# A change to a kernel

A Trainium2 kernel in Tile for eight cores. Each change is traced through the code before it is run; then its result is given, and at the end why.

## The inputs

From the reference program:

~~~python
kernel_name = 'mk_hybrid_d1_jaxref_r8_379b2b'
~~~

The reference program's inputs, by name, type and shape, before any split over the cores:

~~~text
L0_attn_a_x: bfloat16 [4, 512, 128]
L0_attn_a_Wq: bfloat16 [128, 128]
L0_attn_a_Wk: bfloat16 [128, 128]
L0_attn_a_Wv: bfloat16 [128, 128]
L0_attn_a_Wo: bfloat16 [128, 128]
L0_attn_a_bo: bfloat16 [128]
L0_attn_b_A: bfloat16 [256, 16]
L0_attn_b_Bm: bfloat16 [256, 16]
L0_attn_b_Cm: bfloat16 [16, 256]
L0_attn_b_Dv: bfloat16 [256]
L0_attn_b_W_dt: bfloat16 [256, 1]
L0_attn_b_conv_w: bfloat16 [256, 1, 3]
L0_attn_b_W_in: bfloat16 [512, 128]
L0_attn_b_W_out: bfloat16 [128, 256]
L0_ffn_Wg: bfloat16 [8, 128]
L0_ffn_bg: bfloat16 [8]
L0_ffn_bias: bfloat16 [8]
L0_ffn_W1: bfloat16 [8, 512, 128]
L0_ffn_b1: bfloat16 [8, 512]
L0_ffn_W2: bfloat16 [8, 128, 512]
L0_ffn_b2: bfloat16 [8, 128]
L0_ffn_Ws1: bfloat16 [512, 128]
L0_ffn_bs1: bfloat16 [512]
L0_ffn_Ws2: bfloat16 [128, 512]
L0_ffn_bs2: bfloat16 [128]
~~~

## The kernel

This version passes the check below. Parts that the changes do not touch are left out, as marked.

~~~python
import ml_dtypes
import numpy as np
from concourse import bass, mybir
from concourse.kernels.custom_comms.operand import DstId, remote_transfer
from concourse.libnrt import (
    PhysicalAddress,
    get_dma_mask_from_physical,
    logical_to_physical_core_id,
)
BF = mybir.dt.bfloat16
F32 = mybir.dt.float32
AF = mybir.ActivationFunctionType
OP = mybir.AluOpType
AX = mybir.AxisListType
EPS = 1e-5
THR = 1.0
K_ID, K_NEG, K_HM, K_DM, K_N = 0, 128, 256, 272, 288
C_I0, C_I1, C_COS1, C_SIN1, C_N1 = 0, 128, 256, 768, 1280
D_COS2, D_SIN2, D_SOB, D_SPA, D_SOA, D_SPB, D_SIG, D_N2 = 0, 384, 768, 770, 772, 774, 776, 784
SLOTS = ((3, 1), (0, 1), (2, 0), (3, 2), (1, 0))
def input_shard_spec():
    return {"L0_attn_a_x": (("core_a", "core_b"), None, None)}
# ... lines 23 to 31 left out
    c2 = np.zeros((2, 128, D_N2), np.float32)
# ... lines 33 to 36 left out
        def table(fn, slots):
            pos = np.concatenate([SLOTS[i][s] * 128 + np.arange(128, dtype=np.float32) for i in slots])
            return fn(pos[None, :] * inv[(np.arange(128) % 8) // 2][:, None])
# ... lines 40 to 55 left out
def send_arms(tc):
    for arm in tc.SwitchCoreId([mybir.EngineType.Pool], n=512):
        rank = arm.logical % 8
        base = arm.logical - rank
        def to(r, base=base, arm=arm):
            dst = logical_to_physical_core_id(base + r, arm.node_id_4, trn_type="TRN2")
            pa = PhysicalAddress.from_phys(dst)
            src = logical_to_physical_core_id(arm.logical, arm.node_id_4, trn_type="TRN2")
            mask = get_dma_mask_from_physical(src, dst)
            return DstId(rid=pa.rid, pnc=pa.pnc), [1 << b for b in range(16) if mask >> b & 1]
        yield rank, to
def kernel(tc, ins, outs):
# ... lines 68 to 70 left out
    P = lambda n: ins["L0_attn_a_" + n]
    S = lambda n: ins["L0_attn_b_" + n]
# ... lines 73 to 77 left out
    ydr = nc.dram_tensor("ydr", [4, 512, 128], BF)
    V, A, G, T, SP = nc.vector, nc.scalar, nc.gpsimd, nc.tensor, nc.sync
# ... lines 80 to 88 left out
    ):
        cnt = [0]
        def big():
            cnt[0] += 1
            return pbig.tile([128, 1024], F32, name=f"big{cnt[0]}", tag="big")
        def sm(j, dt=F32):
            cnt[0] += 1
            return (psa, psb)[j].tile([128, 512 if dt == F32 else 1024], dt, name=f"s{cnt[0]}", tag=f"s{j}")
        def W(shape, dt, name):
            return wp.tile(shape, dt, name=name)
        def mm(o, l, r, st=True, sp=True):
            return T.matmul(o, lhsT=l, rhs=r, start=st, stop=sp, skip_group_check=True)
        xb = W([128, 4, 128], BF, "xb")
        kc = W([128, K_N], BF, "kc")
        c1 = W([128, C_N1], BF, "c1")
        c2 = W([128, D_N2], BF, "c2")
# ... lines 105 to 134 left out
        A.dma_start(out=c1[:], in_=kc1[bass.ds(s_ * 128, 128), :])
        A.preload_act_table(AF.Exp)
        A.dma_start(out=c2[:], in_=kc2[bass.ds(s_ * 128, 128), :])
        G.dma_start(out=kc[:], in_=kc0[:, :])
        boB = W([128, 128], BF, "boB")
        G.dma_start(out=boB[:], in_=P("bo")[:].partition_broadcast(128))
        Wgn = W([8, 128], BF, "Wgn")
        G.dma_start(out=Wgn[:], in_=Fi("Wg")[:, :])
        gb = W([8, 2], BF, "gb")
        G.dma_start(out=gb[:, 0:1], in_=Fi("bg")[:].unsqueeze(1))
        G.dma_start(out=gb[:, 1:2], in_=Fi("bias")[:].unsqueeze(1))
        mhalf = W([128, 4], F32, "mhalf")
        V.memset(mhalf[:], -0.5)
        wz = W([128, 512], BF, "wz")
        V.memset(wz[:], 0.0)
        warm = sm(1)
        def keep_warm(n):
            for _ in range(n):
                mm(warm[:], wz[:, 0:128], wz[:])
# ... lines 154 to 160 left out
        QA = W([128, 16, 256], BF, "QA")
        QB = W([128, 16, 128], BF, "QB")
        KL = W([128, 256], BF, "KL")
        KH = W([128, 2, 256], BF, "KH")
# ... lines 165 to 168 left out
        A.copy(out=QA[0:64, 8:16, :], in_=wz[0:64, 0:256].unsqueeze(1).to_broadcast([64, 8, 256]))
# ... lines 170 to 173 left out
        A.activation(out=gsq[:], in_=gram[:, 0:256], func=AF.Square)
        A.copy(out=QB[0:64, 8:16, :], in_=wz[0:64, 0:128].unsqueeze(1).to_broadcast([64, 8, 128]))
        def stats(src, nb, tag):
            st = tp.tile([128, nb, 6], F32, name=f"st{tag}", tag=f"st{nb}")
            mv = tp.tile([128, nb, 2], F32, name=f"mv{tag}", tag=f"mv{nb}")
            rs = tp.tile([128, nb], F32, name=f"rs{tag}", tag=f"rs{nb}")
            for j in range(nb):
                V.bn_stats(out=st[:, j, :], in_=src[:, j, :])
            for j in range(nb):
                V.bn_aggr(out=mv[:, j, :], in_=st[:, j, :])
            V.tensor_scalar(out=rs[:], in0=mv[:, :, 1], scalar1=EPS, scalar2=None, op0=OP.add)
            G.tensor_tensor(out=rs[:], in0=rs[:], in1=mhalf[:, 0:nb], op=OP.pow)
            return mv, rs
        def normed(dst, src, mv, rs, j):
            return V.tensor_scalar(
                out=dst, in0=src, scalar1=mv[:, j, 0:1], scalar2=rs[:, j : j + 1], op0=OP.subtract, op1=OP.mult
            )
        ident = kc[:, K_ID : K_ID + 128]
        lo = stats(xb[:, 0:2, :], 2, "a0")
        hi = stats(xb[:, 2:4, :], 2, "a1")
        HM = W([128, 16, 128], BF, "HM")
        G.tensor_copy(out=HM[:], in_=kc[:, K_HM : K_HM + 16].unsqueeze(2).to_broadcast([128, 16, 128]))
        AB = W([128, 2, 2, 16], BF, "AB")
        G.dma_start(out=AB[:, 0], in_=S("A")[:, :].rearrange("(a p) n -> p a n", p=128))
        G.dma_start(out=AB[:, 1], in_=S("Bm")[:, :].rearrange("(a p) n -> p a n", p=128))
        Wdt = W([128, 2, 2], BF, "Wdt")
        G.dma_start(out=Wdt[:, 0, :], in_=S("W_dt")[:, :].rearrange("(a p) o -> p (a o)", p=128))
        G.dma_start(out=Wdt[:, 1, :], in_=S("Dv")[:].rearrange("(a p) -> p a", p=128))
# ... lines 202 to 207 left out
        G.dma_start(out=DvB[:], in_=S("Dv")[:].partition_broadcast(128))
        Winn = W([128, 2, 128], BF, "Winn")
        G.dma_start(out=Winn[:], in_=S("W_in")[256:512, :].rearrange("(a p) d -> p a d", p=128))
        xh = W([128, 4, 128], BF, "xh")
        def norm_in(*blocks):
            for b in blocks:
                normed(xh[:, b, :], xb[:, b, :], *(lo, hi)[b // 2], b % 2)
        norm_in(0, 1)
        wR = W([128, 2, 64, 2], BF, "wR")
        wv = wT[:, 0:2, :].rearrange("p w (i two) -> p w i two", two=2)
        V.tensor_scalar(out=wR[:, :, :, 0], in0=wv[:, :, :, 1], scalar1=-1.0, scalar2=None, op0=OP.mult)
        V.tensor_copy(out=wR[:, :, :, 1], in_=wv[:, :, :, 0])
        norm_in(3, 2)
        wq, wk = wT[:, 0, :], wT[:, 1, :]
        wqr, wkr = (wR[:, i].rearrange("p i t -> p (i t)") for i in range(2))
        sg = W([128, 2], F32, "sg")
        V.tensor_copy(out=sg[:], in_=c2[:, D_SIG : D_SIG + 2])
        for i in range(2):
            V.tensor_copy(out=Va[:, 3 + i, :, 8:9], in_=sg[:, i : i + 1].unsqueeze(1).to_broadcast([128, 16, 1]))
        Fq = sm(1)
        for i in range(2):
            mm(Fq[:, i * 16 : (i + 1) * 16], gsq[:, i * 128 : (i + 1) * 128], kc[:, K_HM : K_HM + 16], i == 0, True)
        ones = W([128, 1], BF, "ones")
        V.memset(ones[:], 1.0)
# ... lines 232 to 234 left out
        safe = W([1, 1], mybir.dt.int32, "safe")
        xs1 = big()
        xs2 = sm(0)
        for i in (1, 0, 2, 3, 4):
            o = xs1[:, i * 128 : (i + 1) * 128] if i < 3 else xs2[:, (i - 3) * 128 : (i - 2) * 128]
            b0, b1 = SLOTS[i]
            mm(o, xh[:, b0, :], c1[:, C_I0 : C_I0 + 128], True, False)
            mm(o, xh[:, b1, :], c1[:, C_I1 : C_I1 + 128], False, True)
        V.tensor_tensor(
            out=Fm[:], in0=Fq[:, 0:32].rearrange("p (i h) -> p i h", i=2),
            in1=kc[:, K_HM : K_HM + 16].unsqueeze(1).to_broadcast([128, 2, 16]), op=OP.mult,
        )
        Ft = sm(1)
        mm(Ft[0:1, 0:32], ones[:], Fm[:].rearrange("p i h -> p (i h)"))
        xT1 = W([128, 384], BF, "xT1")
        xT2 = W([128, 256], BF, "xT2")
        A.copy(out=xT1[:], in_=xs1[:, 0:384])
        V.tensor_copy(out=xT2[:], in_=xs2[:, 0:256])
        V.tensor_copy(out=Fs[:], in_=Ft[0:1, 0:32])
        V.scalar_tensor_tensor(
            out=ok[:], in0=Fs[:, 0:16], scalar=(16.0 / 70.0) ** 4, in1=Fs[:, 16:32], op0=OP.mult, op1=OP.mult
        )
        V.tensor_scalar(out=ok[:], in0=ok[:], scalar1=THR, scalar2=None, op0=OP.is_le)
        V.tensor_reduce(out=safe[:], in_=ok[:], axis=AX.X, op=OP.min)
        qk1 = W([128, 512], BF, "qk1")
        q2 = W([128, 128], BF, "q2")
        pr1, pm1, pq2 = sm(1), big(), big()
        for pp, a, b in ((pr1, wqr, wkr), (pm1, wq, wk)):
            mm(pp[:, 0:256], a, xT1[:, 0:256])
            mm(pp[:, 256:512], b, xT1[:, 128:384])
        for o, a, b in ((0, wqr, wkr), (512, wq, wk)):
            mm(pq2[:, o : o + 128], a, xT2[:, 0:128])
            mm(pq2[:, o + 128 : o + 384], b, xT2[:, 0:256])
        vp = sm(0)
        for i, xv in enumerate((xT1[:, 128:256], xT1[:, 256:384], xT2[:, 0:128], xT2[:, 128:256])):
            mm(vp[:, i * 128 : (i + 1) * 128], xv, wT[:, 2, :])
        vh = lambda i: vp[:, i * 128 : (i + 1) * 128].rearrange("p (h d) -> p h d", h=16)
        r1 = [W([128, 512], BF, f"r1{i}") for i in range(3)]
        r2 = [W([128, 384], BF, f"r2{i}") for i in range(4)]
        A.copy(out=r1[0][:], in_=pr1[:])
        V.tensor_tensor(out=r1[1][:], in0=pm1[:, 0:512], in1=c1[:, C_COS1 : C_COS1 + 512], op=OP.mult)
# ... lines 276 to 279 left out
        V.tensor_tensor(out=r1[2][:], in0=r1[0][:], in1=c1[:, C_SIN1 : C_SIN1 + 512], op=OP.mult)
        V.tensor_tensor(out=qk1[:], in0=r1[1][:], in1=r1[2][:], op=OP.add)
        A.copy(out=r2[0][:], in_=pq2[:, 0:384])
        A.copy(out=r2[1][:], in_=pq2[:, 512:896])
        G.tensor_copy(out=KH[:, 0, :], in_=qk1[:, 256:512])
        def rope2():
            V.tensor_tensor(out=r2[2][:], in0=r2[0][:], in1=c2[:, D_SIN2 : D_SIN2 + 384], op=OP.mult)
            V.tensor_tensor(out=r2[3][:], in0=r2[1][:], in1=c2[:, D_COS2 : D_COS2 + 384], op=OP.mult)
            V.tensor_tensor(out=q2[:], in0=r2[2][:, 0:128], in1=r2[3][:, 0:128], op=OP.add)
            V.tensor_tensor(out=KL[0:64, :], in0=r2[2][0:64, 128:384], in1=r2[3][0:64, 128:384], op=OP.add)
            V.tensor_tensor(out=KH[64:128, 1, :], in0=r2[2][64:128, 128:384], in1=r2[3][64:128, 128:384], op=OP.add)
        def half(h0):
            return slice(0, 64) if h0 < 8 else slice(64, 128)
        def maskA(h0, n):
            r = half(h0)
            V.tensor_tensor(
                out=QA[r, h0 : h0 + n, :].rearrange("p h (b c) -> p h b c", b=2),
                in0=qk1[r, 0:256].rearrange("p (b c) -> p b c", b=2).unsqueeze(1).to_broadcast([64, n, 2, 128]),
                in1=HM[r, h0 : h0 + n, :].unsqueeze(2).to_broadcast([64, n, 2, 128]),
                op=OP.mult,
            )
        def maskB(h0, n):
            r = half(h0)
            V.tensor_tensor(
                out=QB[r, h0 : h0 + n, :], in0=q2[r, :].unsqueeze(1).to_broadcast([64, n, 128]),
                in1=HM[r, h0 : h0 + n, :], op=OP.mult,
            )
# ... lines 307 to 312 left out
        def softexp(sp, name):
            pT = pp_.tile([128, 8, 128], BF, name=name, tag="pT")
            A.activation(out=pT[:].rearrange("p u c -> p (u c)"), in_=sp[:], func=AF.Exp, scale=0.125)
            return pT
        def scoresA(g):
            sp = big()
            for i in range(4):
                h = 4 * g + i
                kk = keys[h // 8]
                mm(sp[:, i * 256 : i * 256 + 128], kk[K_A], QA[:, h, 128:256], True, False)
                mm(sp[:, i * 256 : i * 256 + 128], ident, neg, False, True)
                mm(sp[:, i * 256 + 128 : i * 256 + 256], kk[K_O2], QA[:, h, 0:128])
            return sp
        def valuesA(g, pT):
            for i in range(4):
                h = 4 * g + i
                mm(oA[:, :, h, :], pT[:, 2 * i + 1, :], Va[:, 3:5, h, :], g == 0 and i == 0, False)
                mm(oA[:, 0, h, :], pT[:, 2 * i, :], Va[:, 0, h, :], False, True)
        keysB = (K_A, K_B, K_O1)
        def scoresB(g):
            sp = big()
            for i in range(8):
                h, k = divmod(8 * g + i, 3)
                mm(sp[:, i * 128 : (i + 1) * 128], keys[h // 8][keysB[k]], QB[:, h, :], True, k != 1)
                if k == 1:
                    mm(sp[:, i * 128 : (i + 1) * 128], ident, neg, False, True)
            return sp
        def valuesB(g, pT):
            for i in range(8):
                h, k = divmod(8 * g + i, 3)
                mm(oB[:, h, :], pT[:, i, :], Va[:, k, h, :], g == 0 and i == 0, k == 2)
# ... lines 344 to 348 left out
        def gate_weights():
            V.tensor_copy(out=gc[:], in_=Wgn[:, 0:1])
            V.tensor_scalar(out=Wg2[:], in0=Wgn[:], scalar1=gc[:], scalar2=None, op0=OP.subtract)
            V.tensor_tensor(out=Wg2[:, 0:1], in0=gb[:, 0:1], in1=gb[:, 1:2], op=OP.add)
            pt = sm(0, BF)
            T.transpose(out=pt[:, 0:8], in_=Wg2[:], identity=ident[0:8, 0:8])
            V.tensor_copy(out=WgT[:], in_=pt[:, 0:8])
        A.copy(out=Va[:, 0, :, 0:8], in_=vh(0))
        for i in range(2):
            A.activation(out=Va[:, 3 + i, :, 0:8], in_=vh(1), func=AF.Copy, scale=sg[:, i : i + 1])
        A.copy(out=Va[:, 1:3, :, 0:8], in_=vp[:, 256:512].rearrange("p (b h d) -> p b h d", b=2, h=16))
        def true_max():
            MA = W([128, 256], BF, "MA")
            MB = W([128, 512], BF, "MB")
# ... lines 363 to 366 left out
            maskB(8, 8)
            pt = sm(1, BF)
            T.transpose(out=pt[:, 0:128], in_=neg, identity=ident)
            V.memset(MB[:], 0.0)
            V.tensor_copy(out=MA[:, 0:128], in_=pt[:, 0:128])
            V.tensor_copy(out=MB[:, 256:384], in_=pt[:, 0:128])
            for o, c in ((MA, 1), (MB, 0)):
                V.tensor_scalar(
                    out=o[:, 128:256], in0=sg[:, c : c + 1].to_broadcast([128, 128]), scalar1=-80000.0, scalar2=None,
                    op0=OP.mult,
                )
            bt = big()
            mx = W([128, 3, 16], F32, "mx")
            for g in range(4):
                for i in range(4):
                    o = bt[:, i * 256 : (i + 1) * 256]
                    mm(o, QA[:, 4 * g + i, 128:256], qk1[:, 256:512], True, False)
                    mm(o, ident, MA[:], False, True)
                V.tensor_reduce(
                    out=mx[:, 0, 4 * g : 4 * g + 4], in_=bt[:].rearrange("p (i c) -> p i c", i=4), axis=AX.X, op=OP.max
                )
            for g in range(8):
                for i in range(2):
                    o = bt[:, i * 512 : (i + 1) * 512]
                    q = QB[:, 2 * g + i, :]
                    mm(o[:, 0:256], q, qk1[:, 256:512], True, False)
                    mm(o[:, 256:512], q, KL[:] if g < 4 else KH[:, 1, :], False, False)
                    mm(o, ident, MB[:], False, True)
                V.tensor_reduce(
                    out=mx[:, 1, 2 * g : 2 * g + 2], in_=bt[:].rearrange("p (i c) -> p i c", i=2), axis=AX.X, op=OP.max
                )
            V.tensor_scalar(out=mx[:, 2, :], in0=mx[:, 0, :], scalar1=sg[:, 0:1], scalar2=None, op0=OP.mult)
            V.scalar_tensor_tensor(
                out=mx[:, 2, :], in0=mx[:, 1, :], scalar=sg[:, 1:2], in1=mx[:, 2, :], op0=OP.mult, op1=OP.add
            )
            MT = W([128, 3, 128], BF, "MT")
            V.memset(MT[:], 0.0)
            for c, h in ((64, 0), (0, 8)):
                V.tensor_scalar(out=MT[:, :, c : c + 8], in0=mx[:, :, h : h + 8], scalar1=-1.0, scalar2=None, op0=OP.mult)
                V.scalar_tensor_tensor(
                    out=MT[:, :, c + 8 : c + 16], in0=mx[:, :, h : h + 8], scalar=-1.0, in1=MT[:, :, c : c + 8],
                    op0=OP.mult, op1=OP.subtract,
                )
            pt = sm(1, BF)
            for i in range(3):
                T.transpose(out=pt[:, i * 128 : (i + 1) * 128], in_=MT[:, i, :], identity=ident)
            for r, h in ((slice(64, 80), slice(0, 8)), (slice(0, 16), slice(8, 16))):
                for i, o in enumerate((QA[:, :, 128:256], QB[:, :, :], QA[:, :, 0:128])):
                    V.tensor_tensor(
                        out=o[r, h, :], in0=pt[r, i * 128 : (i + 1) * 128].unsqueeze(1).to_broadcast([16, 8, 128]),
                        in1=kc[r, K_DM + h.start : K_DM + h.stop].unsqueeze(2).to_broadcast([16, 8, 128]), op=OP.mult,
                    )
            V.memset(qk1[64:80, 256:512], 1.0)
# ... lines 420 to 431 left out
        maskB(8, 8)
        ovA = sm(0)
        oA = ovA[:, 0:288].rearrange("p (b h d) -> p b h d", b=2, h=16)
        ovB = sm(1)
        oB = ovB[:, 0:144].rearrange("p (h d) -> p h d", h=16)
        W1p = W([128, 9, 512], BF, "W1p")
# ... lines 438 to 441 left out
        def frames():
            for f in range(2):
                for j in range(2):
                    G.memset(xt[f][j][:, 0:1], 1.0)
                    G.memset(wr[f][j][:], 0.0)
                    G.memset(wr[f][j][:, 8:9], 1.0)
        def post_attn(j):
            rec = tp.tile([128, 16, 1], F32, name=f"rec{j}", tag="rec")
            at = tp.tile([128, 128], BF, name=f"at{j}", tag="at")
            if j == 0:
                o = oA[:, 0]
            else:
                tot = W([128, 16, 9], F32, "tot")
                V.tensor_tensor(out=tot[:], in0=oB, in1=obs[:], op=OP.add)
                o = tot[:]
            V.reciprocal(out=rec[:], in_=o[:, :, 8:9])
            V.tensor_tensor(
                out=at[:].rearrange("p (h d) -> p h d", h=16), in0=o[:, :, 0:8], in1=rec[:].to_broadcast([128, 16, 8]),
                op=OP.mult,
            )
            if j == 0:
                V.tensor_copy(out=obs[:], in_=oA[:, 1])
            yield
            pt = sm(j, BF)
            T.transpose(out=pt[:, 0:128], in_=at[:], identity=ident)
            atT = tp.tile([128, 128], BF, name=f"atT{j}", tag="atT")
            V.tensor_copy(out=atT[:], in_=pt[:, 0:128])
            yield
            po = sm(j)
            b0, b1 = SLOTS[3 if j else 1]
            mm(po[:, 0:128], c1[:, C_I0 : C_I0 + 128], xb[:, b0, :], True, False)
            mm(po[:, 0:128], c1[:, C_I1 : C_I1 + 128], xb[:, b1, :], False, False)
            mm(po[:, 0:128], atT[:], wT[:, 3, :], False, True)
            V.tensor_tensor(out=x1[:, j, :], in0=po[:, 0:128], in1=boB[:], op=OP.add)
        class FFN:
            def __init__(self, f, j, xin, xout):
                self.f, self.j, self.xin, self.xout = f, j, xin, xout
                self.tag = f"{f}{j}"
            def norm(self):
                f, j = self.f, self.j
                mv, rs = stats(self.xin[:, j : j + 1, :], 1, "f" + self.tag)
                yield
                normed(xt[f][j][:, 1:128], self.xin[:, j, 1:128], mv, rs, 0)
                yield
                pt = sm(j, BF)
                T.transpose(out=pt[:, 0:128], in_=xt[f][j][:], identity=ident)
                self.xT = W([128, 128], BF, f"xT{self.tag}")
                V.tensor_copy(out=self.xT[:], in_=pt[:, 0:128])
            def logits(self):
                j = self.j
                lg = sm(j)
                mm(lg[:, 0:8], self.xT[:], WgT[:])
                self.ls = tp.tile([128, 8], F32, name=f"ls{self.tag}", tag="ls")
                self.m8 = tp.tile([128, 8], F32, name=f"m8{self.tag}", tag="m8")
                V.tensor_copy(out=self.ls[:], in_=lg[:, 0:8])
                V.max(out=self.m8[:], in_=self.ls[:])
                self.hs = {}
            def gates(self):
                f, j = self.f, self.j
                th = tp.tile([128, 8], F32, name=f"th{self.tag}", tag="th")
                A.activation(out=th[:], in_=self.ls[:], func=AF.Tanh, scale=0.5)
                self.wf = W([128, 8], F32, f"wf{self.tag}")
                self.acc = W([128, 128], F32, f"acc{self.tag}")
                V.tensor_scalar(out=th[:], in0=th[:], scalar1=0.5, scalar2=0.5, op0=OP.mult, op1=OP.add)
                V.scalar_tensor_tensor(
                    out=self.wf[:], in0=self.ls[:], scalar=self.m8[:, 1:2], in1=th[:], op0=OP.is_ge, op1=OP.mult
                )
                V.tensor_copy(out=wr[f][j][:, 0:8], in_=self.wf[:])
            def gates_T(self):
                f, j = self.f, self.j
                pw = sm(j, BF)
                T.transpose(out=pw[:, 0:128], in_=wr[f][j][:], identity=ident)
                self.wrT = W([128, 128], BF, f"wrT{self.tag}")
                V.tensor_copy(out=self.wrT[:], in_=pw[:, 0:128])
            def up(self, g):
                hb = big()
                n = len(groups[g])
                for i, (e, t) in enumerate(groups[g]):
                    mm(hb[:, i * 128 : (i + 1) * 128], W1p[:, e, t * 128 : (t + 1) * 128], self.xT[:])
                ht = hp.tile([128, 8, 128], BF, name=f"h{self.tag}{g}", tag="h")
                A.activation(
                    out=ht[:, 0:n, :].rearrange("p i c -> p (i c)"), in_=hb[:, 0 : n * 128], func=AF.Gelu
                )
                for i, u in enumerate(groups[g]):
                    self.hs[u] = ht[:, i, :]
            def down(self, g):
                j = self.j
                for e in [e for e, t in groups[g] if t == 3]:
                    po = sm(j)
                    o = po[:, 0:128]
                    for t in range(4):
                        mm(o, self.hs[e, t], W2T[:, t, e, :], t == 0, t == 3 and e != 8)
                    if e == 8:
                        mm(o, self.wrT[:], b2z[:], False, True)
                        V.tensor_tensor(out=self.xout[:, j, :], in0=o, in1=self.acc[:], op=OP.add)
                    else:
                        V.scalar_tensor_tensor(
                            out=self.acc[:], in0=o, scalar=self.wf[:, e : e + 1],
                            in1=self.acc[:] if e else self.xin[:, j, :], op0=OP.mult, op1=OP.add,
                        )
        x2 = W([128, 2, 128], F32, "x2")
        x3 = W([128, 2, 128], F32, "x3")
        x4 = W([128, 2, 128], BF, "x4")
        f1 = [FFN(0, j, x1, x2) for j in range(2)]
        f2 = [FFN(1, j, x3, x4) for j in range(2)]
        def weights1():
            for a in range(9):
                V.tensor_tensor(out=W1p[:, a, :], in0=W1T[:, a, :], in1=w0[:, a, :], op=OP.subtract)
                if a == 2:
                    G.dma_start(
                        out=W1p[0:1, 0:3, :].rearrange("p e h -> p (e h)"),
                        in_=Fi("b1")[0:3, :].rearrange("e h -> (e h)").unsqueeze(0),
                    )
                elif a == 8:
                    G.dma_start(
                        out=W1p[0:1, 3:8, :].rearrange("p e h -> p (e h)"),
                        in_=Fi("b1")[3:8, :].rearrange("e h -> (e h)").unsqueeze(0),
                    )
                    G.dma_start(out=W1p[0:1, 8, :], in_=Fi("bs1")[:].unsqueeze(0))
                yield
        def chain(*gens):
            for g in gens:
                if callable(g):
                    g()
                    yield
                else:
                    yield from g
                    yield
        Wc = W([128, 4, 256], BF, "Wc")
        WoH = W([128, 2, 128], BF, "WoH")
        wm = W([128, 1], F32, "wm")
        Wa = W([128, 128], BF, "Wa")
        Wgm = W([128, 128], BF, "Wgm")
        M1 = W([128, 128], BF, "M1")
        CmO = W([128, 128], BF, "CmO")
        zt = W([128, 2, 128], BF, "zt")
        zT = W([128, 2, 130], BF, "zT")
        stt = W([16, 2, 128, 2], F32, "stt")
        mt = [W([128, 128], BF, f"mt{j}") for j in range(2)]
        EDG = [W([128, 128], BF, f"edg{j}") for j in range(2)]
        SPt = [W([16, 4], F32, f"spt{j}") for j in range(2)]
        zer = W([16, 128], F32, "zer")
        fill = W([128, 2048], BF, "fill")
        wmR = W([128, 128], BF, "wmR")
        def weights2():
            WdR = W([128, 2, 128], BF, "WdR")
            WdB = W([128, 2, 16], BF, "WdB")
            DvW = W([128, 2, 128], BF, "DvW")
            G.tensor_copy(out=WdR[:], in_=Wdt[:, 0, :].unsqueeze(2).to_broadcast([128, 2, 128]))
            G.tensor_tensor(
                out=WdB[:], in0=AB[:, 1, :, :], in1=Wdt[:, 0, :].unsqueeze(2).to_broadcast([128, 2, 16]), op=OP.mult
            )
            yield
            G.tensor_tensor(
                out=DvW[:], in0=Winn[:], in1=Wdt[:, 1, :].unsqueeze(2).to_broadcast([128, 2, 128]), op=OP.mult
            )
            G.memset(Wa[:], 0.0)
            G.memset(Wgm[:], 0.0)
            G.memset(CmO[:], 0.0)
            G.memset(zT[:], 0.0)
            yield
            for j in range(2):
                G.memset(mt[j][:], 0.0)
                G.memset(EDG[j][:], 0.0)
                G.memset(SPt[j][:], 0.0)
            G.memset(zer[:], 0.0)
            yield
            V.tensor_reduce(out=wm[:], in_=WinT[:, 256:512], axis=AX.X, op=OP.add)
            V.tensor_scalar(out=wm[:], in0=wm[:], scalar1=1.0 / 256, scalar2=None, op0=OP.mult)
            V.tensor_copy(out=wmR[:], in_=wm[:].to_broadcast([128, 128]))
            V.tensor_scalar(out=CmZ[0:16, 1, :], in0=CmZ[0:16, 0, :], scalar1=-1.0, scalar2=None, op0=OP.mult)
            V.tensor_scalar(out=WoH[:], in0=WoutT[:], scalar1=0.5, scalar2=None, op0=OP.mult)
            G.memset(fill[:], 0.0)
            for k in range(3):
                G.tensor_tensor(out=Wc[:, k, :], in0=WinT[:, 0:256], in1=cwB[:, :, k], op=OP.mult)
            yield
            pw = sm(0)
            for a in range(2):
                mm(pw[:, 0:16], WdR[:, a, :], AB[:, 0, a, :], a == 0, a == 1)
            for a in range(2):
                mm(pw[:, 16:32], Winn[:, a, :], WdB[:, a, :], a == 0, a == 1)
            for a in range(2):
                mm(pw[:, 128:256], DvW[:, a, :], WoutT[:, a, :], a == 0, a == 1)
            for a in range(2):
                mm(pw[0:16, 256:384], CmT[:, a, :], WoutT[:, a, :], a == 0, a == 1)
            yield
            V.tensor_scalar(out=Wa[:, 0:16], in0=pw[:, 0:16], scalar1=wm[:], scalar2=None, op0=OP.mult)
            V.tensor_copy(out=Wgm[:, 0:16], in_=pw[:, 16:32])
            yield
            V.tensor_copy(out=M1[:], in_=pw[:, 128:256])
            V.tensor_copy(out=CmO[0:16, :], in_=pw[0:16, 256:384])
            yield
            G.tensor_tensor(out=Wc[:, 3, :], in0=WinT[:, 256:512], in1=DvB[:], op=OP.mult)
            G.tensor_tensor(out=Wc[:, 1, :], in0=Wc[:, 1, :], in1=Wc[:, 3, :], op=OP.subtract)
            G.dma_start(
                out=ydr[:, :, :].rearrange("b (p c) d -> p b (c d)", p=128),
                in_=fill[:].rearrange("p (b c) -> p b c", b=4),
            )
        steps = [("A", g) for g in range(4)] + [("B", g) for g in range(6)]
        scores = lambda t: (scoresA if t[0] == "A" else scoresB)(t[1])
        side = chain(post_attn(0), f1[0].norm())
        wgen = weights1()
        def late_loads():
            yield
            yield
            G.dma_start(out=b2z[0:8, :], in_=Fi("b2")[:, :])
            G.dma_start(out=b2z[8:9, :], in_=Fi("bs2")[:].unsqueeze(0))
            G.dma_start(out=CmZ[0:16, 0, :], in_=S("Cm")[:, :])
        lw = late_loads()
        w2 = weights2()
        vals = lambda t, p: (valuesA if t[0] == "A" else valuesB)(t[1], p)
        prev = None
        for i, (blk, g) in enumerate(steps):
            pT = softexp(sp_next, f"pT{i}")
            if i + 1 < len(steps):
                sp_next = scores(steps[i + 1])
            if i == 1:
                frames()
            if i == 4:
                gate_weights()
            if prev:
                vals(*prev)
            prev = ((blk, g), pT)
            for _ in range({3: 3, 5: 2, 6: 2, 7: 2}.get(i, 0)):
                next(wgen, None)
            for _ in range({4: 1, 5: 1, 6: 2, 8: 1}.get(i, 0)):
                next(side, None)
            next(lw, None)
            if i in (3, 4, 5, 9):
                next(w2, None)
            if i == 8:
                for _ in side:
                    pass
                a_ = f1[0]
                a_.logits()
        for _ in wgen:
            pass
        A.preload_act_table(AF.Gelu)
        a_.gates()
        a_.up(0)
        next(w2)
        vals(*prev)
        zc = [zT[:, j, 1:129] for j in range(2)]
        def ssm_pre(j):
            mv, rs = stats(x2[:, j : j + 1, :], 1, f"s{j}")
            yield
            normed(zt[:, j, :], x2[:, j, :], mv, rs, 0)
            pt = sm(j, BF)
            T.transpose(out=pt[:, 0:128], in_=zt[:, j, :], identity=ident)
            V.tensor_copy(out=zc[j], in_=pt[:, 0:128])
            yield
            ap = sm(j)
            mm(ap[:, 0:128], Wa[:], zc[j])
            mm(ap[:, 128:256], wmR[:], zc[j])
            mm(ap[:, 256:384], Wgm[:], zc[j])
            dts = tp.tile([16, 128], F32, name=f"dts{j}", tag="dts")
            u = tp.tile([16, 128], F32, name=f"u{j}", tag="u")
            V.tensor_copy(out=dts[:], in_=ap[0:16, 128:256])
            V.tensor_tensor(out=u[:], in0=ap[0:16, 256:384], in1=dts[:], op=OP.mult)
            yield
            for k, d1, init in ((1, u, 0.0), (0, zer, 1.0)):
                V.tensor_tensor_scan(
                    out=stt[:, j, :, k], data0=ap[0:16, 0:128], data1=d1[:], initial=init, op0=OP.mult, op1=OP.add
                )
        def exchange(cc, j):
            for rank, to in send_arms(tc):
                d, e = to(rank ^ 1)
                me, f = to(rank)
                par = rank & 1
                sem = cc.sems[j].sem
                tr = [
                    remote_transfer(dst_ids=[d], dma_engine_mask=e[i], remote_sem=sem, src=src, dst=dst)
                    for i, (src, dst) in enumerate(
                        [(zt[0:1, j, :], EDG[j][0:1, :]), (zt[127:128, j, :], EDG[j][1:2, :])]
                    )
                ]
                so = 2 * par if j == 0 else 2 * (1 - par)
                for i, t in enumerate((d, me)):
                    m = sum([q for q in (e, f)[i] if q > e[1]][4 * i : 4 * i + 4])
                    tr.append(
                        remote_transfer(
                            dst_ids=[t], dma_engine_mask=m, remote_sem=sem, src=stt[:, j, 127, :],
                            dst=SPt[j][:, so : so + 2],
                        )
                    )
                cc.remote_dma_fused(tr)
            cc.wait_inc(cc.sems[j], 10, acquire=[EDG[j][:], SPt[j][:]])
        cr = W([16, 4], F32, "cr")
        car = W([16, 2], F32, "car")
        def carries():
            s0, s1 = sg[0:16, 0:1], sg[0:16, 1:2]
            c1_, P1, E1, P2, E2 = (SPt[0][:, 1:2], SPt[0][:, 2:3], SPt[0][:, 3:4], SPt[1][:, 0:1], SPt[1][:, 1:2])
            V.tensor_scalar(out=car[:, 0:1], in0=c1_, scalar1=s0, scalar2=None, op0=OP.mult)
            V.scalar_tensor_tensor(out=cr[:, 0:1], in0=c1_, scalar=P1, in1=E1, op0=OP.mult, op1=OP.add)
            yield
            V.scalar_tensor_tensor(out=cr[:, 1:2], in0=cr[:, 0:1], scalar=P2, in1=E2, op0=OP.mult, op1=OP.add)
            V.tensor_scalar(out=cr[:, 2:3], in0=cr[:, 1:2], scalar1=s1, scalar2=None, op0=OP.mult)
            V.scalar_tensor_tensor(out=car[:, 1:2], in0=cr[:, 0:1], scalar=s0, in1=cr[:, 2:3], op0=OP.mult, op1=OP.add)
        def ssm_main(j):
            yd = big()
            y, D = yd[:, 0:256], yd[:, 512:768]
            for e in range(2):
                es = slice(e * 128, (e + 1) * 128)
                mm(y[:, es], Wc[:, 3, es], zc[j], e == 0, False)
                mm(D[:, es], Wc[:, 0, es], zT[:, j, 0:128], e == 0, False)
                mm(D[:, es], Wc[:, 1, es], zc[j], False, False)
                mm(D[:, es], Wc[:, 2, es], zT[:, j, 2:130], False, False)
            return y, D
        def ssm_state(j):
            V.scalar_tensor_tensor(
                out=mt[j][0:16, :], in0=stt[:, j, :, 0], scalar=car[:, j : j + 1], in1=stt[:, j, :, 1], op0=OP.mult,
                op1=OP.add,
            )
        def ssm_post(j, y, D):
            for e in range(2):
                es = slice(e * 128, (e + 1) * 128)
                mm(y[:, es], CmZ[:, 0, es], mt[j][:], False, True)
            th = tp.tile([128, 256], F32, name=f"tg{j}", tag="tg")
            A.activation(out=th[:], in_=y, func=AF.Tanh, scale=0.5)
            for e in range(2):
                es = slice(e * 128, (e + 1) * 128)
                mm(D[:, es], CmZ[:, 1, es], mt[j][:], False, False)
            yield
            hp_ = sm(j)
            so, sp_ = (D_SOB, D_SPA) if j == 0 else (D_SOA, D_SPB)
            mm(hp_[:, 0:2], zt[:, 1 - j, :], c2[:, so : so + 2], True, False)
            mm(hp_[:, 0:2], EDG[j][:], c2[:, sp_ : sp_ + 2], False, True)
            hl = tp.tile([128, 2], BF, name=f"hl{j}", tag="hl")
            V.tensor_copy(out=hl[:], in_=hp_[:, 0:2])
            po = sm(j)
            o = po[:, 0:128]
            mm(o, zc[j], ident, True, False)
            mm(o, zc[j], M1[:], False, False)
            mm(o, mt[j][:], CmO[:], False, False)
            yield
            for e in range(2):
                es = slice(e * 128, (e + 1) * 128)
                mm(D[:, e * 128 : e * 128 + 1], Wc[:, 0, es], hl[:, 0:1], False, False)
                mm(D[:, e * 128 + 127 : e * 128 + 128], Wc[:, 2, es], hl[:, 1:2], False, e == 1)
            yield
            t = tp.tile([128, 256], BF, name=f"tz{j}", tag="tz")
            V.scalar_tensor_tensor(out=t[:], in0=th[:], scalar=1.0, in1=D, op0=OP.add, op1=OP.mult)
            yield
            for e in range(2):
                mm(o, t[:, e * 128 : (e + 1) * 128], WoH[:, e, :], False, e == 1)
            V.tensor_tensor(out=x3[:, j, :], in0=o, in1=x2[:, j, :], op=OP.add)
        def run(gen):
            for _ in gen:
                pass
        def weave(main, *sides):
            for i, m in enumerate(main):
                m()
                for sd, steps_ in sides:
                    for _ in range(steps_.get(i, 0)):
                        next(sd, None)
        side = chain(post_attn(1), f1[1].norm())
        up = lambda f, g: lambda: f.up(g)
        dn = lambda f, g: lambda: f.down(g)
        a_, b_ = f1
        next(side)
        weave(
            [up(a_, 1), dn(a_, 0), a_.gates_T, up(a_, 2), dn(a_, 1), up(a_, 3), dn(a_, 2), up(a_, 4)],
            (w2, {0: 1, 1: 1}),
            (side, {0: 1, 1: 1, 2: 1, 3: 1, 5: 1}),
        )
        run(w2)
        run(side)
        b_.logits()
        b_.gates()
        b_.up(0)
        a_.down(3)
        a_.down(4)
        b_.gates_T()
        shared = [EDG[0][:], EDG[1][:], SPt[0][:], SPt[1][:], ydr[:, :, :]]
        with tc.collective(replica_groups=[list(range(8))], shared_outs=shared, sems=4) as cc:
            side = ssm_pre(0)
            weave(
                [up(b_, 1), dn(b_, 0), up(b_, 2), dn(b_, 1), up(b_, 3), dn(b_, 2), up(b_, 4), dn(b_, 3)],
                (side, {0: 1, 1: 1, 3: 1, 5: 1}),
            )
            run(side)
            exchange(cc, 0)
            b_.down(4)
            yA, DA = ssm_main(0)
            sB = ssm_pre(1)
            next(sB)
            cg = carries()
            next(cg)
            ssm_state(0)
            post = ssm_post(0, yA, DA)
            next(post)
            next(sB)
            next(post)
            next(sB)
            next(post)
            next(post)
            run(sB)
            exchange(cc, 1)
            run(post)
            n0 = f2[0].norm()
            next(n0)
            yB, DB = ssm_main(1)
            run(cg)
            ssm_state(1)
            post = ssm_post(1, yB, DB)
            next(post)
            next(n0)
            next(post)
            run(n0)
            f2[0].logits()
            f2[0].gates()
            f2[0].up(0)
            next(post)
            next(post)
            side = chain(post, f2[1].norm())
            def send(j):
                for rank, to in send_arms(tc):
                    d, e = to(0)
                    b, s = divmod(rank, 2)
                    blk = 3 - s if j else s
                    cc.remote_dma_fused(
                        [
                            remote_transfer(
                                dst_ids=[d], dma_engine_mask=sum(e[:8]), remote_sem=cc.sems[2 + j].sem,
                                src=x4[:, j, :], dst=ydr[b, blk * 128 : blk * 128 + 128, :],
                            )
                        ]
                    )
                    if rank == 0:
                        cc.wait_inc(cc.sems[2 + j], 64, acquire=[ydr[:, :, :]])
                SP.dma_start(out=out[:, j * 256 : j * 256 + 256, :], in_=ydr[:, j * 256 : j * 256 + 256, :])
            a_, b_ = f2
            weave(
                [up(a_, 1), dn(a_, 0), a_.gates_T, up(a_, 2), dn(a_, 1), up(a_, 3), dn(a_, 2), up(a_, 4)],
                (side, {0: 1, 1: 1, 2: 1, 3: 1, 4: 1, 5: 1}),
            )
            run(side)
            b_.logits()
            b_.gates()
            b_.up(0)
            a_.down(3)
            a_.down(4)
            send(0)
            b_.gates_T()
            for g in range(1, 5):
                b_.up(g)
                b_.down(g - 1)
            b_.down(4)
            send(1)
~~~

## The check

Each version is built for the chip and then run in the instruction-level simulator with its race detector on. The run must end, and the outputs must be finite and agree with the reference within bounds. A version can fail by a data race, a semaphore race, a deadlock, NaN or inf, wrong values, a read of memory that it has not written, or a refusal by the build. The simulator fills memory that was never written with NaN and refuses most reads of bytes that still belong to an earlier tile. Tile gives a tile its slot at its first write; tiles of one tag take their slots in the order in which the code first writes them, while other ready work may be reordered; a deadlock over slots is found when the kernel is built.

## Change 1, to the kernel above

~~~diff
--- before.py
+++ after.py
@@ -496,10 +496,11 @@
                 V.tensor_copy(out=self.ls[:], in_=lg[:, 0:8])
                 V.max(out=self.m8[:], in_=self.ls[:])
                 self.hs = {}
+            def gates_a(self):
+                self.th = th = tp.tile([128, 8], F32, name=f"th{self.tag}", tag="th")
+                A.activation(out=th[:], in_=self.ls[:], func=AF.Tanh, scale=0.5)
             def gates(self):
-                f, j = self.f, self.j
-                th = tp.tile([128, 8], F32, name=f"th{self.tag}", tag="th")
-                A.activation(out=th[:], in_=self.ls[:], func=AF.Tanh, scale=0.5)
+                f, j, th = self.f, self.j, self.th
                 self.wf = W([128, 8], F32, f"wf{self.tag}")
                 self.acc = W([128, 128], F32, f"acc{self.tag}")
                 V.tensor_scalar(out=th[:], in0=th[:], scalar1=0.5, scalar2=0.5, op0=OP.mult, op1=OP.add)
@@ -657,7 +658,7 @@
                 sp_next = scores(steps[i + 1])
             if i == 1:
                 frames()
-            if i == 4:
+            if i == 3:
                 gate_weights()
             if prev:
                 vals(*prev)
@@ -677,9 +678,6 @@
         for _ in wgen:
             pass
         A.preload_act_table(AF.Gelu)
-        a_.gates()
-        a_.up(0)
-        next(w2)
         vals(*prev)
         zc = [zT[:, j, 1:129] for j in range(2)]
         def ssm_pre(j):
@@ -738,12 +736,12 @@
             V.tensor_scalar(out=cr[:, 2:3], in0=cr[:, 1:2], scalar1=s1, scalar2=None, op0=OP.mult)
             V.scalar_tensor_tensor(out=car[:, 1:2], in0=cr[:, 0:1], scalar=s0, in1=cr[:, 2:3], op0=OP.mult, op1=OP.add)
         def ssm_main(j):
-            yd = big()
-            y, D = yd[:, 0:256], yd[:, 512:768]
+            yd = sm(j)
+            y, D = yd[:, 0:256], yd[:, 256:512]
             for e in range(2):
                 es = slice(e * 128, (e + 1) * 128)
                 mm(y[:, es], Wc[:, 3, es], zc[j], e == 0, False)
-                mm(D[:, es], Wc[:, 0, es], zT[:, j, 0:128], e == 0, False)
+                mm(D[:, es], Wc[:, 0, es], zT[:, j, 0:128], False, False)
                 mm(D[:, es], Wc[:, 1, es], zc[j], False, False)
                 mm(D[:, es], Wc[:, 2, es], zT[:, j, 2:130], False, False)
             return y, D
@@ -756,21 +754,20 @@
             for e in range(2):
                 es = slice(e * 128, (e + 1) * 128)
                 mm(y[:, es], CmZ[:, 0, es], mt[j][:], False, True)
-            th = tp.tile([128, 256], F32, name=f"tg{j}", tag="tg")
-            A.activation(out=th[:], in_=y, func=AF.Tanh, scale=0.5)
             for e in range(2):
                 es = slice(e * 128, (e + 1) * 128)
                 mm(D[:, es], CmZ[:, 1, es], mt[j][:], False, False)
-            yield
-            hp_ = sm(j)
+            th = tp.tile([128, 256], F32, name=f"tg{j}", tag="tg")
+            A.activation(out=th[:], in_=y, func=AF.Tanh, scale=0.5)
+            yield
+            po = sm(j)
+            hp_, o = po[:, 128:130], po[:, 0:128]
             so, sp_ = (D_SOB, D_SPA) if j == 0 else (D_SOA, D_SPB)
-            mm(hp_[:, 0:2], zt[:, 1 - j, :], c2[:, so : so + 2], True, False)
-            mm(hp_[:, 0:2], EDG[j][:], c2[:, sp_ : sp_ + 2], False, True)
+            mm(hp_, zt[:, 1 - j, :], c2[:, so : so + 2], True, False)
+            mm(hp_, EDG[j][:], c2[:, sp_ : sp_ + 2], False, True)
             hl = tp.tile([128, 2], BF, name=f"hl{j}", tag="hl")
-            V.tensor_copy(out=hl[:], in_=hp_[:, 0:2])
-            po = sm(j)
-            o = po[:, 0:128]
-            mm(o, zc[j], ident, True, False)
+            V.tensor_copy(out=hl[:], in_=hp_)
+            mm(o, zc[j], ident, False, False)
             mm(o, zc[j], M1[:], False, False)
             mm(o, mt[j][:], CmO[:], False, False)
             yield
@@ -788,41 +785,54 @@
         def run(gen):
             for _ in gen:
                 pass
-        def weave(main, *sides):
-            for i, m in enumerate(main):
-                m()
-                for sd, steps_ in sides:
-                    for _ in range(steps_.get(i, 0)):
-                        next(sd, None)
+        a_, b_ = f1
         side = chain(post_attn(1), f1[1].norm())
-        up = lambda f, g: lambda: f.up(g)
-        dn = lambda f, g: lambda: f.down(g)
-        a_, b_ = f1
+        a_.gates_a()
+        a_.up(0)
         next(side)
-        weave(
-            [up(a_, 1), dn(a_, 0), a_.gates_T, up(a_, 2), dn(a_, 1), up(a_, 3), dn(a_, 2), up(a_, 4)],
-            (w2, {0: 1, 1: 1}),
-            (side, {0: 1, 1: 1, 2: 1, 3: 1, 5: 1}),
-        )
-        run(w2)
-        run(side)
+        a_.up(1)
+        next(side)
+        a_.gates()
+        next(side)
+        next(side)
+        a_.up(2)
+        a_.down(0)
+        a_.up(3)
+        next(side)
+        a_.down(1)
+        next(w2)
+        a_.up(4)
+        next(side)
         b_.logits()
+        b_.gates_a()
+        b_.up(0)
+        a_.down(2)
+        a_.gates_T()
+        a_.down(3)
+        next(w2)
+        a_.down(4)
         b_.gates()
-        b_.up(0)
-        a_.down(3)
-        a_.down(4)
-        b_.gates_T()
         shared = [EDG[0][:], EDG[1][:], SPt[0][:], SPt[1][:], ydr[:, :, :]]
         with tc.collective(replica_groups=[list(range(8))], shared_outs=shared, sems=4) as cc:
             side = ssm_pre(0)
-            weave(
-                [up(b_, 1), dn(b_, 0), up(b_, 2), dn(b_, 1), up(b_, 3), dn(b_, 2), up(b_, 4), dn(b_, 3)],
-                (side, {0: 1, 1: 1, 3: 1, 5: 1}),
-            )
+            next(side)
+            b_.up(1)
+            next(w2)
+            b_.down(0)
+            run(w2)
+            b_.up(2)
+            next(side)
+            b_.down(1)
+            b_.up(3)
+            next(side)
+            b_.down(2)
+            b_.up(4)
             run(side)
             exchange(cc, 0)
+            b_.gates_T()
+            yA, DA = ssm_main(0)
+            b_.down(3)
             b_.down(4)
-            yA, DA = ssm_main(0)
             sB = ssm_pre(1)
             next(sB)
             cg = carries()
@@ -838,22 +848,16 @@
             run(sB)
             exchange(cc, 1)
             run(post)
-            n0 = f2[0].norm()
+            a_, b_ = f2
+            n0 = a_.norm()
             next(n0)
             yB, DB = ssm_main(1)
-            run(cg)
-            ssm_state(1)
-            post = ssm_post(1, yB, DB)
-            next(post)
-            next(n0)
-            next(post)
             run(n0)
-            f2[0].logits()
-            f2[0].gates()
-            f2[0].up(0)
-            next(post)
-            next(post)
-            side = chain(post, f2[1].norm())
+            a_.logits()
+            a_.gates_a()
+            a_.up(0)
+            a_.gates()
+            a_.up(1)
             def send(j):
                 for rank, to in send_arms(tc):
                     d, e = to(0)
@@ -870,21 +874,37 @@
                     if rank == 0:
                         cc.wait_inc(cc.sems[2 + j], 64, acquire=[ydr[:, :, :]])
                 SP.dma_start(out=out[:, j * 256 : j * 256 + 256, :], in_=ydr[:, j * 256 : j * 256 + 256, :])
-            a_, b_ = f2
-            weave(
-                [up(a_, 1), dn(a_, 0), a_.gates_T, up(a_, 2), dn(a_, 1), up(a_, 3), dn(a_, 2), up(a_, 4)],
-                (side, {0: 1, 1: 1, 2: 1, 3: 1, 4: 1, 5: 1}),
-            )
-            run(side)
+            run(cg)
+            ssm_state(1)
+            post = ssm_post(1, yB, DB)
+            next(post)
+            a_.up(2)
+            next(post)
+            a_.down(0)
+            next(post)
+            next(post)
+            a_.up(3)
+            run(post)
+            n1 = b_.norm()
+            next(n1)
+            a_.down(1)
+            a_.up(4)
+            next(n1)
+            a_.down(2)
+            run(n1)
             b_.logits()
-            b_.gates()
+            b_.gates_a()
             b_.up(0)
+            a_.gates_T()
             a_.down(3)
             a_.down(4)
             send(0)
+            b_.gates()
+            b_.up(1)
             b_.gates_T()
-            for g in range(1, 5):
+            for g in range(2, 5):
+                b_.down(g - 2)
                 b_.up(g)
-                b_.down(g - 1)
+            b_.down(3)
             b_.down(4)
             send(1)
~~~

### Trace

1. The hunks in order:
   - `gates_a` splits off the `th` tile (tag "th") and its Tanh; `gates` reads `self.th`.
   - `gate_weights()` moves from i == 4 to i == 3 (one `sm(0)` bank, `Wg2`, `WgT`).
   - `a_.gates()`, `a_.up(0)` and `next(w2)` leave the place before the last `vals(*prev)`.
   - `ssm_main` takes `sm(j)` in place of `big()`: y is columns 0-255 and D columns 256-511, and D loses its start flag.
   - `ssm_post` runs the D matmuls before the Tanh, and puts `hp_` (columns 128-129) and `o` (0-127) in one `sm(j)` tile.
   - The f1 section is unrolled. Two `w2` steps and `run(w2)` change place; `run(w2)` now stands inside `tc.collective`. `b_.gates_T` moves after `exchange(cc, 0)`.
   - The f2 section is unrolled, with `run(cg)` and `ssm_post(1)` placed after `a_.up(1)`.

2. `gates_a` and `gates`. Does any `gates` run before its `gates_a`? The first block's order is `a_.gates_a`, up(0), up(1), `a_.gates`, then `b_.gates_a`, ..., `b_.gates` before the collective. In f2 it is `a_.gates_a`, up(0), `a_.gates`, and later `b_.gates_a`, then `b_.gates` after `send(0)`. Each `th` is consumed before the next `th` is created, so one slot is enough. The same holds for `ls` and `m8`: `b_.logits()` comes after `a_.gates()`.

3. `gate_weights` at i == 3. Its `pt = sm(0, BF)` is written while `ovA` is still open, since `valuesA(3)` comes at i == 4. The earlier placement also wrote `pt` before `valuesA(3)` in the trace, and `ovA` is read only by `post_attn(0)`. A single slot in `psa` would therefore have been a cycle already, so at least two slots exist. The same two are enough here. `Wgn` and `gb` are loaded well before the loop.

4. Bits in `yd`. Can D without a start flag add to stale data? The first matmul is `mm(y[:, es], Wc[:, 3, es], zc[j], e == 0, False)` with e = 0, on all 128 partitions. The Trainium skill says that `first_mm` clears the whole 2 KiB bank on the quadrants written, and that a later matmul finding a clear bit overwrites. 512 fp32 is exactly one bank. D's e = 0 matmul therefore overwrites columns 256-383, the next two add, and e = 1 does the same on 384-511. No second start reaches the bank. Matmuls run in program order, and Tile keeps accesses to one bank in order. D is sound.

5. `hp_` and `o` in one bank. The start on `hp_` clears the bank, the EDG matmul adds to columns 128-129, V copies them to `hl`, and then `mm(o, zc[j], ident, False, False)` overwrites clear columns 0-127. There is no start after that. The V read beside a PE write to the same bank is ordered by the bank tracking. The Tanh reads y beside D's bank and is ordered against the edge matmuls likewise.

6. Slots of `sm(j)`. For j = 0, `yd` lives from `ssm_main(0)` to the `t` instruction, and `po` needs a second slot. Between them only `sm(1)` users appear: `b_.down(3)`, `b_.down(4)` and `ssm_pre(1)`. For j = 1, `yd` is followed by `po`; the f2 `a_` work uses `sm(0)`, and `b_.norm` starts after `run(post)`. The tile `pw` holds one `sm(0)` slot from after `a_.down(1)` until M1 and CmO are copied, while `a_.down(2)`, `gates_T`, `down(3)` and `down(4)` rotate through the other. Two slots suffice if `psb` matches `psa`; the pool lines are left out.

7. Tag "h". Up to four `ht` tiles are open: a2, a3, a4 and b0, before `a_.down(2)`. Could this deadlock with only two slots? Gelu of a4 would wait for a2's release, which needs `a_.down(2)` on PE. Ahead of it on PE stand up(4), the norm transpose, `b_.logits` and `b_.up(0)`. The last needs only the second `big` slot, and `down(2)` needs nothing from the stalled ACT. No cycle forms.

8. `side` trips: y1 after up(0), y2 after up(1), y3 and y4 after `a_.gates`, y5 after up(3), y6 after up(4). The sixth has written `xT`, and `b_.logits()` follows it. For `ssm_post(0)`, trip 2 reads `zt[:, 1]`, written by the second `next(sB)` just before. For `ssm_pre(0)`, `x2[:, 0]` is complete after `a_.down(4)`. `wrT` of b exists before `b_.down(4)`.

9. `w2` segments. Trips at i = 3, 4, 5, 9 run segments 1-4. After `a_.down(1)` comes segment 5 (`pw`), and before `a_.down(4)` segment 6 (`Wa`, `Wgm`). After `b_.up(1)` comes segment 7 (`M1`, `CmO`), and `run(w2)` runs segment 8. `Wa` precedes `ssm_pre(0)` trip 3, and the `Wc` updates precede `ssm_main(0)`. Local order is good.

10. Segment 8 also holds `G.dma_start(out=ydr[:, :, :]..., in_=fill[:]...)`. Earlier, `run(w2)` stood before `with tc.collective(..., shared_outs=shared, sems=4)`, and `shared` contains `ydr[:, :, :]`. Now the fill is issued after the collective opens. Can a peer write `ydr` on rank 0 without being ordered after rank 0's fill? `send(0)` on each rank targets `to(0)` and writes `ydr[b, blk * 128 : ...]`, overlapping the fill's bytes.

11. What could order them? `exchange` sends only to `rank ^ 1` and to itself, and waits for 10 on its own semaphore. Rank 7 learns from rank 6 alone; nothing in the exchange runs from rank 0's segment 8 to rank 7. Rank 0's `wait_inc(cc.sems[2], 64, acquire=[ydr])` orders its read after arrivals, not the arrivals after the fill. Rank 1 alone gets an edge from rank 0 through the exchange.

12. The remaining edge is the collective's ready signal, by which peers learn that the shared outputs may be written. If it follows accesses made before entry, it covered the old fill and does not cover this one. The EDG and SPt memsets are in segment 3 and remain covered. The Trainium skill does not say when the ready signal is raised; a signal raised only at the first remote DMA would cover a fill traced before `exchange(cc, 0)`. That is the one line of escape.

13. f2 ending: `b_.up(1)`, `gates_T`, then down(0)/up(2), down(1)/up(3), down(2)/up(4), down(3), down(4). Each down has its up and its gates ahead of it. `x4[:, 0]` is final before `send(0)`. `run(cg)` follows `exchange(cc, 1)`.

14. Weighing: the PSUM repacking, slots and generators close. The open place is the fill of `ydr` on rank 0 against remote writes from ranks 2 to 7, which no printed wait orders once the fill is inside the collective. Lateness makes a real overwrite improbable, but a detector of unordered accesses would report the pair. The forecast is a data race on `ydr`, with doubt resting on when readiness is signalled.

Verdict before the run: it fails with a data race (chance of passing: 42 in 100).

### Result

The version failed with a data race.

~~~text
concourse.bass_interp.WorkerRaceCondition: Worker process crashed during simulation: 1 (exit code 1)
Worker 1 raised bass_rust.RaceCondition: Multi-core race on ydr: prior op issued by core 0, current op issued by core 0 (detected on core 0)
WRITE(ydr) without proper synchronization with prior op WRITE(ydr) that updates DMASW2_88 to 48, but this WRITE only waited on DMASW2_88 >= 32. The prior op is SDMA packets on SWDGE queue 0 (qPoolDynamic) engines 0,1,2,3,4,5,6,7,8,9,10,11,12,13,14,15 (#18 on engine 0).
Prior Instruction I-1025 :  PL DMACopy wait:S[DMAHOSTGEN0_88]>=16 out=[dt.bfloat16@ydr_set:[[512, 128], [65536, 4], [1, 512]]] in=[dt.bfloat16@fill_504_set:[[2048, 128], [512, 4], [1, 512]]] queue=qPoolDynamic mode=Copy oob_is_err=True cce_op=AluOpType.bypass single_packet=False ant_dge_precooked=False  update:S[DMASW2_88]+=16 layer=timed_kernel
Current Instruction I-2407 :  PL RemoteDMAHostgenTriggerAnt wait:S[monotonic_255]>=R[Pool_monotonic_255_cnt] out=[dt.bfloat16@ydr_set:[[1, 1], [1, 16384]]] in=[dt.bfloat16@x4_486_set:[[256, 128], [1, 128]]] local_sem_update=SyncUpdate(sync_type='semaphore', id=130, ant_name='DMAHOSTGEN3_88', update_mode='sem-add-imm', update_value=8, update_reg=None) dma_engine_masks=[255] alu_ops=[0] n_srcs=[1] n_dsts=[1] dst_core_ids=[4] dst_routing_ids=[0] dst_write_sems=[103] dst_write_sem_names=['collective_2_88'] src_core_ids=[256] src_read_sems=[256] src_read_sem_names=['']  layer=timed_kernel
Prior Instruction Traceback:
File "kernel.py", line 822, in kernel
run(w2)
File "kernel.py", line 786, in run
for _ in gen:
File "kernel.py", line 637, in weights2
G.dma_start(
Current Instruction Traceback:
File "kernel.py", line 901, in kernel
send(0)
E
~~~

## Trying a fix

Steps 10 to 12 found it. Here both writes of `ydr` are core 0's: I-1025, the fill, raises DMASW2_88 to 48; I-2407, `send(0)`, waited for only 32. The fill must precede the collective; segment 4, beside its `fill` memset, keeps the new schedule.

~~~diff
--- before.py
+++ after.py
@@ -616,4 +616,8 @@
             for k in range(3):
                 G.tensor_tensor(out=Wc[:, k, :], in0=WinT[:, 0:256], in1=cwB[:, :, k], op=OP.mult)
+            G.dma_start(
+                out=ydr[:, :, :].rearrange("b (p c) d -> p b (c d)", p=128),
+                in_=fill[:].rearrange("p (b c) -> p b c", b=4),
+            )
             yield
             pw = sm(0)
@@ -635,8 +639,4 @@
             G.tensor_tensor(out=Wc[:, 3, :], in0=WinT[:, 256:512], in1=DvB[:], op=OP.mult)
             G.tensor_tensor(out=Wc[:, 1, :], in0=Wc[:, 1, :], in1=Wc[:, 3, :], op=OP.subtract)
-            G.dma_start(
-                out=ydr[:, :, :].rearrange("b (p c) d -> p b (c d)", p=128),
-                in_=fill[:].rearrange("p (b c) -> p b c", b=4),
-            )
         steps = [("A", g) for g in range(4)] + [("B", g) for g in range(6)]
         scores = lambda t: (scoresA if t[0] == "A" else scoresB)(t[1])
~~~

The fill is now traced in the trip at i == 9, before the collective opens, as in the passing kernel, so readiness covers it on every rank. `fill` is zeroed in the same segment, and segment 8 keeps only `Wc` work on local tiles. No tile or slot is added. The remaining risk is a second fault later in the run, in the f2 order or the shared PSUM banks, that the early stop hid; the trace found none. Chance of passing: 88 in 100.

The patched version passed the check.

The run confirms that the reported race is gone and that no second fault stood behind it in the simulator; the patched version was not run on a chip. The patch cures the fault: the fill is issued before the collective opens, as in the passing kernel. It gives up only the late place of the fill. Segments 5 and 6 also run before entry and could hold it. "Readiness covers it on every rank" remains likely, since no printed line shows the ready step.

## Why change 1 failed

Rule, from the message: a write of bytes that an earlier DMA writes must be ordered after that DMA is complete, as by a wait for its full count. Before the change, `run(w2)` stood ahead of `with tc.collective(...)`, and entry covered the fill, likely through its ready step. Inside the block the `cc.wait_inc` on `ydr` holds this core's later SP load of `ydr` and stands behind the push of `send(0)`, so it cannot order the fill before that push.

On a chip this fill would likely have landed long before, though no wait orders it before the push.

The trace in hindsight. The forecast was right. Steps 10 to 12 decided it, but for the sentence of step 11 named below: the `ydr` fill moved inside the collective.

Step 11 is false, as an order on the fill, in "Rank 1 alone gets an edge from rank 0 through the exchange": core 0's own Pool trigger in `send(0)`, after both exchanges, still lacked the fill's full count, so no exchange send had waited for the fill. Step 14 is too narrow in "remote writes from ranks 2 to 7": the reported writer is core 0 itself, and the message reports no pair with another rank.

Step 12's escape, a ready signal late enough to cover the fill, was a guess; the result shows that core 0's push was not covered. Steps 6 and 7 rest on left-out pool sizes and `groups`. Step 4 says too much in "Tile keeps accesses to one bank in order": two TensorE accesses to one bank get queue order only; the patched version keeps this packing and passes.

To carry over. When set-up work moves across `with tc.collective(..., shared_outs=...)`, check whether it still writes a shared buffer before entry; inside the block, look for a wait on that write's full count before every remote push into the buffer, the core's own push included.
